# A change to a kernel

A Trainium2 kernel in raw Bass. Each change is traced through the code before it is run; then its result is given, and at the end why.

## The kernel

This version passes the check below. Parts that the changes do not touch are left out, as marked.

~~~python
import concourse.bass as bass
from concourse import mybir
from contextlib import ExitStack
INPUTS = ['x', 'src', 'dst', 'edge_attr_3', 'L0_gnn_W1', 'L0_gnn_b1', 'L0_gnn_W2',
          'L0_mix_Wq', 'L0_mix_Wk', 'L0_mix_Wv', 'L0_mix_Wo', 'L0_mix_bo', 'L0_mix_ln1_g', 'L0_mix_ln1_b',
          'L0_mix_W1', 'L0_mix_b1', 'L0_mix_W2', 'L0_mix_b2', 'L0_mix_ln2_g', 'L0_mix_ln2_b',
          'L0_ffn_gate_w', 'L0_ffn_gate_b', 'L0_ffn_w1', 'L0_ffn_b1', 'L0_ffn_w2', 'L0_ffn_b2',
          'L0_ffn_gamma', 'L0_ffn_beta']
def build(nc, x, src, dst, edge_attr, gnn_W1, gnn_b1, gnn_W2,
          Wq, Wk, Wv, Wo, bo, ln1_g, ln1_b, W1, b1, W2, b2, ln2_g, ln2_b,
          gate_w, gate_b, ew1, eb1, ew2, eb2, gamma, beta, out):
    f32, f32r, bf16, i32 = mybir.dt.float32, mybir.dt.float32r, mybir.dt.bfloat16, mybir.dt.int32
    ALU, ACT, AX = mybir.AluOpType, mybir.ActivationFunctionType, mybir.AxisListType
    ds = bass.ds
    N, D = x.shape
    T = 125
    NT = N // T
    GT = 5
    NG = NT // GT
# ... lines 20 to 29 left out
    ET = 125
# ... lines 31 to 41 left out
    EA = 3
    NE, F = ew1.shape[0], ew1.shape[2]
    NFE = F // 128
    SL = 128
    MT = (2 * N + NE * (SL - 1)) // SL
# ... lines 47 to 53 left out
    slot_in = dram("slot_in", (MT * SL, D), f32)
    slot_out = dram("slot_out", (MT * SL, D), f32)
    with ExitStack() as ctx:
        def sb(name, shape, dt=f32):
            return ctx.enter_context(nc.sbuf_tensor(name, shape, dt))
        def pb(name, shape, dt=f32):
            return ctx.enter_context(nc.psum_tensor(name, shape, dt))
        def sem(name):
            return ctx.enter_context(nc.semaphore(name))
        X = sb("X", [T, NT * D])
        agg = sb("agg", [T, NT * D])
# ... lines 65 to 83 left out
        hn = sb("hn", [T, GT, D])
        es = sb("es", [T, GT, D])
        qe = sb("qe", [T, GT, D])
        TT = sb("TT", [128, KD, GT * T])
        QT = sb("QT", [128, KD, GT * T])
        V5 = sb("V5", [T, GT, KD, 129])
# ... lines 90 to 93 left out
        mv5 = sb("mv5", [T, GT, 2])
        std5 = sb("std5", [T, GT])
        mvA = sb("mvA", [T, NT, 2])
        stdA = sb("stdA", [T, NT])
        rstd_t = sb("rstd_t", [T, NT])
        st5b = sb("st5b", [T, GT, 6])
        mv5b = sb("mv5b", [T, GT, 2])
        std5b = sb("std5b", [T, GT])
        rs5b = sb("rs5b", [T, GT])
# ... lines 103 to 176 left out
        gam_s = sb("gam_s", [T, D])
        bet_s = sb("bet_s", [T, D])
# ... lines 179 to 196 left out
        ejf = sb("ejf", [1, MT])
        ej_row = sb("ej_row", [1, MT], i32)
        pos1f = sb("pos1f", [T, NT])
# ... lines 200 to 207 stand in the diff
        W2e = [W2_s[:, NFE * i:NFE * i + NFE, :] for i in range(2)] + [
            SC[:, 2 * KD * F + NFE * D * i:2 * KD * F + NFE * D * (i + 1)].rearrange("p (c d) -> p c d", d=D) for i in range(2)]
        b1e = [sb(f"b1e{i}", [128, NFE]) for i in range(XB)]
        b2e = [sb(f"b2e{i}", [128, D])[:, :] for i in range(2)] + [eT[:, i, 0:D] for i in range(2)]
        xs = [sb(f"xs{i}", [128, D])[:, :] for i in range(2)] + [TT[:, i, 0:D] for i in range(2)]
# ... lines 213 to 218 stand in the diff
        x_in = [sem(f"x_in{i}") for i in range(NG)]
        gw_in, par_in, dst_in, br_in, late_in = sem("gw_in"), sem("par_in"), sem("dst_in"), sem("br_in"), sem("late_in")
# ... lines 221 to 227 stand in the diff
        base_step, bc_ready, bc_cp = sem("base_step"), sem("bc_ready"), sem("bc_cp")
        t_step, t_idx, rows_in, t_cast, t_T, t_cp, a_split, rounds_done = (sem(n) for n in (
            "t_step", "t_idx", "rows_in", "t_cast", "t_T", "t_cp", "a_split", "rounds_done"))
        a_out = [sem(f"a_out{i}") for i in range(2)]
        st_ready, e_done, z_done, r_done, lo_done, oh_done, s_done, acc_done = (sem(n) for n in (
            "st_ready", "e_done", "z_done", "r_done", "lo_done", "oh_done", "s_done", "acc_done"))
        g_in = [sem(f"g_in{i}") for i in range(PG * ST)]
        at_in = [sem(f"at_in{i}") for i in range(PG)]
        settle_pool, settle_dve, settle_act, settle_pe = (sem(f"settle_{n}") for n in ("pool", "dve", "act", "pe"))
        lnc_done = sem("lnc_done")
        ring_full, ring_act, row_full, row_dve = (sem(n) for n in ("ring_full", "ring_act", "row_full", "row_dve"))
        hn_done = sem("hn_done")
        wA_in, wQ_in, wF_in = sem("wA_in"), sem("wQ_in"), sem("wF_in")
        a_stat, a_aggr, a_mv, a_std, a_rstd = (sem(n) for n in ("a_stat", "a_aggr", "a_mv", "a_std", "a_rstd"))
        b_stat, b_aggr, b_std, b_rstd = (sem(n) for n in ("b_stat", "b_aggr", "b_std", "b_rstd"))
        l_init, k_max, m_new, nb_done, cd_done, m_cp, corr_done = (sem(n) for n in (
            "l_init", "k_max", "m_new", "nb_done", "cd_done", "m_cp", "corr_done"))
        cn_done, rk_done = sem("cn_done"), sem("rk_done")
        q_max, q_exp, q_sum, q_rec, q_norm = (sem(n) for n in ("q_max", "q_exp", "q_sum", "q_rec", "q_norm"))
# ... lines 247 to 253 stand in the diff
            "fi_in", "f_u", "f_stat", "f_aggr", "f_std", "f_rstd", "f_n", "out_done", "fp_cp"))
        def tile(buf, t, n=1):
            return buf[:, ds(t * D, n * D)]
        RING_GA, RING_GB = 2 * GT + 4, 3 * GT + 2 * NF
        ROW_GA, ROW_GB = GT + 2, 3 * GT
        RING_A, RING_L = NT, NG * RING_GA + 1 + NG * RING_GB
# ... lines 260 to 262 left out
        HN_L = 3 * NT
# ... lines 264 to 268 left out
        RING_B, ROW_B = RING_M + 1, ROW_M + GT + KD
# ... lines 270 to 281 left out
        def pe_edges(ge, group, s, first=False):
# ... lines 283 to 293 left out
        def dve_low(ge, s):
            for k in range(2):
                nc.vector.wait_ge(r_done, ge * 2 + (k + 1))
                nc.vector.scalar_tensor_tensor(zl[:, k, :], z[:, k, :], 0.0, zr[:, s, k, :].bitcast(f32), ALU.max, ALU.subtract).then_inc(lo_done, 1)
        def dve_acc(ge, reg):
# ... lines 299 to 301 left out
            nc.vector.tensor_tensor(part, sum_bank[0:T, 0:D], part, ALU.add).then_inc(acc_done, 1)
# ... lines 303 to 309 left out
        def dve_edges(e, ge, group, s, first=False, last=False):
# ... lines 311 to 314 left out
            for k in range(2):
# ... lines 316 to 318 left out
                nc.vector.tensor_tensor(z[:, k, :], edge_bank[k][0:ET, :],
                                        G[:, ST * s + 2 * k:ST * s + 2 * k + 2, :].rearrange("p j d -> p (j d)"),
                                        ALU.add).then_inc(z_done, 1)
# ... lines 322 to 342 left out
        def sp_attr(ge, e, s, first=False):
# ... lines 344 to 366 left out
        def dve_tables_b(r):
# ... lines 368 to 372 left out
            rows = attr_rows.rearrange("p (c e a) -> p c a e", e=ET, a=EA)
# ... lines 374 to 434 left out
        def _(sp):
# ... lines 436 to 459 left out
            sp.dma_start(gw_s[:, :, :], gate_w.rearrange("(k p) e -> p k e", p=128)).then_inc(late_in, 16)
            sp.dma_start(gb_s[:, :], gate_b.unsqueeze(0).to_broadcast([T, NE])).then_inc(late_in, 16)
            sp.dma_start(gam_s[:, :], gamma.unsqueeze(0).to_broadcast([T, D])).then_inc(late_in, 16)
            sp.dma_start(bet_s[:, :], beta.unsqueeze(0).to_broadcast([T, D])).then_inc(late_in, 16)
# ... lines 464 to 468 left out
            for i in range(8):
                sp.dma_start(slot_in.rearrange("(a i p) d -> i p a d", i=8, p=128)[i],
                             zerob[:, :].unsqueeze(1).to_broadcast([128, MT // 8, D])).then_inc(slots_zero, 16)
# ... lines 472 to 488 left out
            with sp.Fori(0, NG) as g:
                for j in range(GT):
                    sp.wait_ge(row_dve, g * GT + j + 2)
                    sp.dma_start(P_d[ds((g * GT + j) * T, T), :], es[:, j, :]).then_inc(p_out[j], 16)
            sp.wait_ge(xcopied, NT + GT)
            sp.dma_start(xn_d.rearrange("(t p) d -> p t d", p=T), X[:, :].rearrange("p (t d) -> p t d", d=D)).then_inc(xn_out, 16)
# ... lines 495 to 516 left out
            with sp.Fori(EG_LAST + 1, NEG) as g:
# ... lines 518 to 520 left out
            with sp.Fori(0, NG) as g:
                sp.wait_ge(row_dve, g * (2 * GT) + ROW_C + 1)
                sp.dma_start(es[:, :, :], xn_d[ds(g * GT * T, GT * T), :].rearrange("(t p) d -> p t d", p=T)).then_inc(c_in, 16)
                sp.dma_start(qe[:, :, :], x[ds(g * GT * T, GT * T), :].rearrange("(t p) d -> p t d", p=T)).then_inc(c_in, 16)
            def store_tile(m, s):
                sp.dma_start(slot_out[ds(m * SL, SL), :], yo[s][:, :]).then_inc(yo_out[s], 16)
            def expert_tile(m, s, first=False):
                ex = sp.value_load(ej_row[0:1, ds(m, 1)], min_val=0, max_val=NE - 1)
                if not first:
                    sp.wait_ge(row_dve, m + (ROW_E + 2 - XB))
                    store_tile(m - XB, s % 2)
                load(xs[s], slot_in[ds(m * SL, SL), :], xs_in[s])
                load(W1e[s], ew1[ds(ex, 1)].rearrange("o (k p) f -> p (o k) f", p=128), w1_in[s])
                load(b1e[s][:, :], eb1[ds(ex, 1), :].rearrange("o (p c) -> p (o c)", c=NFE), w1_in[s])
                load(W2e[s], ew2[ds(ex, 1)].rearrange("o (p c) d -> p (o c) d", c=NFE), w2_in[s])
                load(b2e[s], eb2[ds(ex, 1), :].to_broadcast([128, D]), w2_in[s])
            sp.wait_ge(r_pos, 3)
            sp.wait_ge(sc_out, 2 * NT * 16)
            for s in range(XB):
                expert_tile(s, s, first=True)
            with sp.Fori(1, MT // XB) as i:
                for s in range(XB):
                    expert_tile(i * XB + s, s)
            for s in range(XB):
                sp.wait_ge(row_dve, MT + (ROW_E + 2 - XB + s))
# ... lines 546 to 553 stand in the diff
            for t, v in ((ident, 0.0), (identb, 0.0), (headmask, 1.0), (tri, 1.0)):
                pool.memset(t[:, :], v).then_inc(cdep, 1)
            pool.memset(ones[:, :], 1.0).then_inc(consts, 1)
            pool.memset(onesb[:, :], 1.0).then_inc(consts, 1)
            pool.memset(epsc[:, :], EPS).then_inc(consts, 1)
            pool.memset(V5[:, :, :, 128:129], 1.0).then_inc(consts, 1)
# ... lines 560 to 583 left out
            pool.memset(agg[:, :], 0.0).then_inc(consts, 1)
# ... lines 585 to 588 left out
            for q in range(4):
                for j in range(3):
                    for h in range(KD):
                        o = 32 * q + 9 * j
                        pool.tensor_copy(WS[:, h, q, o:o + 9].rearrange("p (i c) -> p i c", c=EA),
                                         wparts[:, j, h, 0:EA].unsqueeze(1).to_broadcast([128, 3, EA])).then_inc(ws_done, 1)
                        pool.tensor_copy(WS[:, h, q, 32 * q + 27 + j:32 * q + 28 + j], wparts[:, j, h, EA:EA + 1]).then_inc(ws_done, 1)
            for j in range(GT):
                pool.wait_ge(p_out[j], 16 * NG + 16)
            pool.wait_ge(t_cp, 5)
            pool_edges(0)
# ... lines 600 to 637 stand in the diff
            act.sem_inc(xcopied, GT)
            act.wait_ge(wT_T, 1)
            act.activation(W1T[:, :, :].rearrange("p k d -> p (k d)"), bank[6][:, :], ACT.Copy).then_inc(wT_cp, 1)
            for i in range(2):
                act.wait_ge(wT_T, 2 + i)
                act.activation(W2T[:, 2 * i:2 * i + 2, :].rearrange("p k d -> p (k d)"), bank[7 if i == 0 else 5][:, :], ACT.Copy).then_inc(wT_cp, 1)
            def std(to, var, s):
                act.activation(to, var, ACT.Sqrt, bias=epsc[0:T, :]).then_inc(s, 1)
# ... lines 646 to 649 left out
                                         bias=shift(k), scale=gain(k))
                ins.then_inc(ring_act, 1)
            def copy_tile(u, loc, to, w, parts=128):
# ... lines 653 to 661 stand in the diff
                    act.activation(tile(X, g * GT + j), hn[:, j, :], ACT.Copy).then_inc(xcopied, 1)
                    copy_tile(g * GT + j, j, TT[:, :, j * T:(j + 1) * T], T)
            act.wait_ge(ws_done, 49)
            act.activation(Wst[:, :], bank[5][:, :].bitcast(bf16), ACT.Copy).then_inc(wT_cp, 1)
# ... lines 666 to 674 left out
            with act.Fori(0, L) as l:
                act.wait_ge(ring_act, l * RING_L + (RING_A + 1))
                act.sem_inc(settle_act, 1)
                act.activation(lnc[:, :], lnp[:, ds(l * 8, 8)], ACT.Copy).then_inc(lnc_done, 1)
                act.activation(b1c[:, :], b1_s[:, ds(l * NF, NF)], ACT.Copy).then_inc(lnc_done, 1)
                act.wait_ge(lnc_done, l * 2 + 2)
                act.sem_inc(settle_act, 1)
                def ln_col(w, k):
                    return lnc[:, 2 * w + k:2 * w + k + 1]
                act.wait_ge(a_mv, l * NG + NG)
                std(stdA[:, :], mvA[:, :, 1], a_std)
                both(l * EG_L + EG_FIRST)
                def normalised(u, loc):
                    for j in range(GT):
                        features(u + j, loc + j, j, lambda k: ln_col(0, k), lambda k: ln_col(1, k))
# ... lines 690 to 704 left out
                def q_softmax(r, n):
                    act.wait_ge(row_dve, r + GT + 1)
                    act.sem_inc(settle_act, 1)
                    act.activation(qe[:, :, :], qe[:, :, :], ACT.Exp, scale=SCALE).then_inc(q_exp, 1)
# ... lines 709 to 713 left out
                def second(g, last=False):
                    n0, u0 = l * NT + g * GT, l * RING_L + g * RING_GB + (RING_A + RING_B)
# ... lines 716 to 719 left out
                    act.wait_ge(b_aggr, n0 + GT)
# ... lines 721 to 742 left out
            with act.Fori(EG_LAST, NEG) as e:
                both(e)
            more_rounds(act, act_tables, lambda r: both(r * NEG), lambda e, ge: both(ge), lambda r: both(r * NEG + (NEG - 1)))
            with act.Fori(0, NG) as g:
# ... lines 747 to 756 left out
                std(std5[:, :], mv5[:, :, 1], c_std)
                for j in range(GT):
                    act.wait_ge(hn_done, g * GT + (HN_C + j + 1))
                    copy_tile(pt0 + 2 * GT + j, 2 * GT + j, TT[:, :, j * T:(j + 1) * T], T)
                act.activation(tile(agg, g * GT, GT), hn[:, :, :].rearrange("p j d -> p (j d)"), ACT.Copy).then_inc(c_zcp, 1)
# ... lines 762 to 771 stand in the diff
            def hidden(u, s):
                act.wait_ge(ring_full, u + 1)
# ... lines 774 to 783 left out
            with act.Fori(0, MT // XB - 1) as i:
# ... lines 785 to 788 left out
            with act.Fori(0, NG) as g:
                act.wait_ge(f_aggr, g * GT + GT)
                std(std5b[:, :], mv5b[:, :, 1], f_std)
        @block.tensor
        def _(pe):
            pe.sem_inc(s_done, 2)
            pe.sem_inc(cn_done, 1)
# ... lines 796 to 819 left out
            def tile_T(u, loc, rows, parts=T):
                to = slot(u, loc)
# ... lines 822 to 824 left out
            def row(u, loc, products, cols=D, parts=T):
                to = row_slot(u, loc)
# ... lines 827 to 830 left out
            with pe.Fori(0, NG) as g:
                for j in range(GT):
                    pe.wait_ge(hn_done, g * GT + j + 1)
# ... lines 834 to 854 left out
            with pe.Fori(0, L) as l:
# ... lines 856 to 858 left out
                def normalised(h, u, loc):
                    for j in range(GT):
                        pe.wait_ge(hn_done, h + j + 1)
                        tile_T(u + j, loc + j, hn[:, j, :])
                normalised(l * HN_L + NT, l * RING_L + RING_A, 0)
                with pe.Fori(0, NG) as g:
# ... lines 865 to 867 left out
                    for pc, (a, b) in enumerate(PC):
                        for h in range(KD):
                            loc = 2 * pc + h
                            pe.wait_ge(ring_act, u0 + 1)
                            to = slot(u0 + loc, loc)
# ... lines 873 to 879 left out
                    for pc, (a, b) in enumerate(PC):
                        for j in range(a, b):
                            loc = 4 + j
                            pe.wait_ge(ring_act, u0 + (2 * pc + 3))
                            to = slot(u0 + loc, loc)
# ... lines 885 to 888 left out
                    for pc, (a, b) in enumerate(PC):
                        to = row_slot(r0 + GT + pc, GT + pc)
# ... lines 891 to 906 left out
                to = slot(uM, 0)
# ... lines 908 to 918 left out
                def second(g, last=False):
                    n0, h0 = l * NG + g, l * HN_L + g * (2 * GT) + (2 * NT + GT)
# ... lines 921 to 935 left out
                    for f in range(NF):
                        for pc, (a, b) in enumerate(PC):
                            loc = 2 * GT + 2 * f + pc
                            pe.wait_ge(ring_act, u0 + GT + b + 1)
                            to = slot(u0 + loc, loc)
# ... lines 941 to 961 left out
            def pe_first(r):
                pe.wait_ge(t_cp, r * 5 + 5)
                pe.sem_inc(settle_pe, 1)
# ... lines 965 to 969 left out
            pe.wait_ge(late_in, 64)
            with pe.Fori(0, NG) as g:
# ... lines 972 to 981 left out
                for j in range(GT):
                    pe.wait_ge(hn_done, g * GT + (HN_C + j + 1))
# ... lines 984 to 1009 left out
            def expert_tile(m, mi, s, first=False, last=False):
                u = m * 2 + (RING_E + 1)
                pe.wait_ge(ring_act, u + 1 if first else u)
# ... lines 1013 to 1015 left out
                if not first:
# ... lines 1017 to 1021 left out
            expert_tile(0, 0, 0, first=True)
            with pe.Fori(0, MT // XB - 1) as i:
# ... lines 1024 to 1030 left out
        @block.vector
        def _(dve):
            dve.sem_inc(z_done, 4)
# ... lines 1034 to 1040 stand in the diff
            for j in range(GT):
                dve.sem_inc(p_out[j], 16)
            chain = [0]
# ... lines 1044 to 1050 left out
            dve.tensor_reduce(hl[:, 0:EC], dt, AX.X, ALU.max)
            link(dve.tensor_reduce(hl[:, EC:2 * EC], dt, AX.X, ALU.min))
            link(dve.tensor_tensor(above, hl[:, :].unsqueeze(2).to_broadcast([EP, 2 * EC, NT - 1]),
                                   thr[:, :].unsqueeze(1).to_broadcast([EP, 2 * EC, NT - 1]), ALU.is_ge))
            link(dve.tensor_reduce(hlb[:, :], above, AX.X, ALU.add))
            link(dve.scalar_tensor_tensor(hlb[:, 0:EC], hlb[:, 0:EC], 1.0, hlb[:, EC:2 * EC], ALU.add, ALU.subtract))
            dve.tensor_tensor(spread, ident[0:EP, 0:EP].unsqueeze(1).to_broadcast([EP, 2 * EC, EP]),
                              hlb[:, :].unsqueeze(2).to_broadcast([EP, 2 * EC, EP]), ALU.mult).then_inc(bc_ready, 1)
# ... lines 1059 to 1063 left out
            dve.tensor_tensor(w4r[:, :, :], w4[:, :, :], wparts[:, 0, :, :], ALU.subtract).then_inc(wparts_done, 1)
# ... lines 1065 to 1067 left out
            dve.tensor_tensor(wparts[:, 2, :, :], w4r[:, :, :], wparts[:, 1, :, :], ALU.subtract).then_inc(wparts_done, 1)
# ... lines 1069 to 1071 left out
            dve.tensor_tensor(browr[:, :], browf[:, :], bparts[:, 0, :], ALU.subtract).then_inc(brp_done, 1)
# ... lines 1073 to 1075 left out
            dve.tensor_tensor(bparts[:, 2, :], browr[:, :], bparts[:, 1, :], ALU.subtract).then_inc(brp_done, 1)
# ... lines 1077 to 1081 left out
            link(dve.tensor_tensor_scan(cum[:, :], n_bc, n_bc, 0.0, ALU.add, ALU.max))
            dve.tensor_scalar(rjunk[:, :], thr2[:, :], cum[0:1, NS - 1:NS], None, ALU.is_lt, ALU.add, accum_out=rcnt[:, :])
            link(dve.tensor_tensor(junk, n_bc, cum[:, :], ALU.subtract))
            dve.tensor_copy(rounds_i[:, :], rcnt[:, :]).then_inc(rounds_done, 1)
            link(dve.tensor_tensor(junk, junk, lo_bc, ALU.add))
            dve.memset(dg[:, NS - 1:NS], 0.0)
            link(dve.tensor_tensor(dg[:, 0:NS - 1], junk[:, 1:NS], junk[:, 0:NS - 1], ALU.subtract))
            dve_tables_a(0)
            def aggregate(s_stat, s_aggr, n, st, mv):
                for j in range(GT):
                    dve.wait_ge(s_stat, n + j + 1)
                    dve.sem_inc(settle_dve, 1)
                    dve.bn_aggr(mv[:, j, :], st[:, j, :]).then_inc(s_aggr, 1)
            def stats(rows, s_stat, s_aggr, n, st, mv):
                dve.sem_inc(settle_dve, 1)
# ... lines 1097 to 1121 stand in the diff
                dve_edges(e * PG + s, group * PG + s, group, s, first=first, last=last)
            def both(e, group, first=False, last=False):
                for s in range(PG):
                    edges(e, group, s, first=first and s == 0, last=last and s == PG - 1)
            for e in range(EG_FIRST):
                both(e, e, first=e == 0)
            dve.wait_ge(xcopied, NT + GT)
            for i in range(2):
                dve.wait_ge(a_out[i], AC // 2 * 48)
# ... lines 1131 to 1137 stand in the diff
                both(l * EG_L + EG_FIRST, l * EG_L + EG_FIRST)
                dve.memset(ctxS[:, :, :], 0.0).then_inc(l_init, 1)
# ... lines 1140 to 1149 stand in the diff
                def first(g, after):
                    eg = l * EG_L + g + (EG_FIRST + EG_A)
                    u0, r0, q0 = l * RING_L + g * RING_GA + (RING_A + GT), l * ROW_L + g * ROW_GA + ROW_A, l * (2 * NG) + g * 2
                    for pc, (a, b) in enumerate(PC):
                        for h in range(KD):
                            loc = 2 * pc + h
                            dve.wait_ge(ring_full, u0 + loc + 1)
                            dve.reduce_max(pm[:, h:h + 1], RING[loc % 3][:, 0:(b - a) * T], axis=AX.X).then_inc(k_max, 1)
# ... lines 1158 to 1162 left out
                        dve.tensor_scalar(nb[:, pc, :], mN[:, :], -SCALE, None, ALU.mult).then_inc(nb_done, 1)
                        dve.wait_ge(nb_done, q0 + pc + 1)
                        dve.scalar_tensor_tensor(cdiff[:, pc, :], mO[:, :], SCALE, nb[:, pc, :], ALU.mult, ALU.add).then_inc(cd_done, 1)
                        dve.wait_ge(cd_done, q0 + pc + 1)
                        dve.tensor_copy(mO[:, :], mN[:, :]).then_inc(m_cp, 1)
                        for j in range(a, b):
                            dve.wait_ge(row_full, r0 + j + 1)
                            dve.tensor_copy(V5[:, j, :, 0:128], ROW[j % 2][0:T, 0:D].rearrange("p (k n) -> p k n", k=KD)).then_inc(row_dve, 1)
                    edges(eg, eg, 0)
                    dve.wait_ge(row_full, r0 + GT)
                    dve.sem_inc(settle_dve, 1)
# ... lines 1174 to 1189 left out
                def queries(r, rloc, n):
                    for j in range(GT):
                        q_ps = heads(ROW[(rloc + j) % 2][0:T, 0:D])
                        dve.wait_ge(row_full, r + j + 1)
                        dve.reduce_max(qm[:, j, :], q_ps, axis=AX.X).then_inc(q_max, 1)
                        dve.wait_ge(q_max, n * GT + j + 1)
                        dve.tensor_tensor(heads(qe[:, j, :]), q_ps, per_head(qm[:, j, :]), ALU.subtract).then_inc(row_dve, 1)
                def q_softmax(n):
                    dve.wait_ge(q_exp, n + 1)
                    dve.reduce_sum(qs[:, :, :].rearrange("p j h -> p (j h)"), all_heads, axis=AX.X).then_inc(q_sum, 1)
                    dve.wait_ge(q_sum, n + 1)
                    dve.reciprocal(qr[:, :, :], qs[:, :, :]).then_inc(q_rec, 1)
                    dve.wait_ge(q_rec, n + 1)
                    dve.tensor_tensor(all_heads, all_heads, qr[:, :, :].rearrange("p j h -> p (j h)").unsqueeze(2).to_broadcast([T, GT * H, DH]),
                                      ALU.mult).then_inc(q_norm, 1)
                rM, eM = l * ROW_L + (ROW_A + ROW_M), l * EG_L + (EG_FIRST + EG_M)
                dve.wait_ge(row_dve, rM + 1)
                dve.reciprocal(rk[:, :], ctxS[:, :, 128]).then_inc(rk_done, 1)
                dve.tensor_tensor(ctxN[:, :, :], ctxS[:, :, 0:128], headmask[:, :].unsqueeze(1).to_broadcast([128, KD, 128]),
                                  ALU.mult).then_inc(cn_done, 1)
# ... lines 1210 to 1214 left out
                for h in range(KD):
                    dve.wait_ge(row_full, rM + (GT + h + 1))
                    dve.tensor_scalar(M_s[:, h, :], ROW[(GT + h) % 2][:, 0:D], rk[:, h:h + 1], None, ALU.mult).then_inc(row_dve, 1)
                def second(g, last=False):
                    n0, lg = l * NT + g * GT, l * NG + g
# ... lines 1220 to 1224 left out
                    def with_stats(write, written, s_stat, s_aggr, n, st, mv):
                        def stat(j):
                            dve.wait_ge(row_dve, written(j))
                            dve.sem_inc(settle_dve, 1)
                            dve.bn_stats(st[:, j, :], tile(X, g * GT + j)).then_inc(s_stat, 1)
# ... lines 1230 to 1235 left out
                    def residual(j, loc):
                        dve.wait_ge(row_full, r0 + loc + 1)
                        dve.tensor_tensor(tile(X, g * GT + j), ROW[loc % 2][0:T, 0:D], tile(X, g * GT + j), ALU.add).then_inc(row_dve, 1)
                    with_stats(lambda j: residual(j, j), lambda j: r0 + j + 2, b_stat, b_aggr, n0, st5b, mv5b)
                    dve.wait_ge(b_std, lg + 1)
                    dve.reciprocal(rs5b[:, :], std5b[:, :]).then_inc(b_rstd, 1)
                    dve.wait_ge(b_rstd, lg + 1)
                    dve.wait_ge(b_aggr, n0 + GT)
                    for j in range(GT):
                        dve.tensor_scalar(hn[:, j, :], tile(X, g * GT + j), mv5b[:, j, 0:1], rs5b[:, j:j + 1],
                                          ALU.subtract, ALU.mult).then_inc(hn_done, 1)
                    step(0)
                    step(1)
                    if not last:
                        dve.wait_ge(ring_full, u0 + 2 * GT)
                        dve.sem_inc(settle_dve, 1)
                        normalised(g + 1)
# ... lines 1253 to 1258 left out
                    def output(j):
                        if j % 2:
                            step(6 + j // 2)
                        if j == 1 and not last:
# ... lines 1263 to 1269 stand in the diff
            for e in range(EG_LAST, NEG):
                both(e, e, last=e == NEG - 1)
            dve_acc(NPAIR - 1, block_of(NPAIR - 1))
# ... lines 1273 to 1279 left out
            more_rounds(dve, tables, lambda r: both(0, r * NEG, first=True), lambda e, ge: both(e, ge), dve_last)
            dve.wait_ge(late_in, 64)
            with dve.Fori(0, NG) as g:
                r0 = g * (2 * GT) + ROW_C
                dve.tensor_copy(hn[:, :, :].rearrange("p j d -> p (j d)"), tile(agg, g * GT, GT)).then_inc(c_agg, 1)
# ... lines 1285 to 1290 left out
                dve.reciprocal(rn[:, :], nrm[:, :]).then_inc(c_rn, 1)
                dve.wait_ge(c_rn, g * 2 + 2)
                dve.wait_ge(c_in, g * 32 + 32)
                for j in range(GT):
                    dve.scalar_tensor_tensor(HL[:, j, :], HL[:, j, :], rn[:, j:j + 1], qe[:, j, :], ALU.mult, ALU.add).then_inc(c_y, 1)
                for j in range(GT):
                    dve.wait_ge(c_y, g * (2 * GT) + j + 1)
                    dve.tensor_tensor(tile(X, g * GT + j), HL[:, j, :], tile(X, g * GT + j), ALU.add).then_inc(c_y, 1)
# ... lines 1299 to 1301 left out
                dve.reciprocal(rs5b[:, :], std5[:, :]).then_inc(c_rstd, 1)
                dve.wait_ge(c_rstd, g + 1)
                for j in range(GT):
                    dve.tensor_scalar(hn[:, j, :], tile(X, g * GT + j), mv5[:, j, 0:1], rs5b[:, j:j + 1],
                                      ALU.subtract, ALU.mult).then_inc(hn_done, 1)
                for j in range(GT):
                    dve.wait_ge(row_full, r0 + GT + j + 1)
                    dve.tensor_tensor(LG[:, ds((g * GT + j) * NE, NE)], ROW[(GT + j) % 2][0:T, 0:NE], gb_s[:, :], ALU.add).then_inc(row_dve, 1)
# ... lines 1310 to 1328 left out
            dve.tensor_tensor(e21[:, :], m2[:, :], m1[:, :], ALU.subtract).then_inc(r_mask, 1)
            dve.tensor_tensor(mask, sel1, sel2, ALU.add).then_inc(r_mask, 1)
# ... lines 1331 to 1340 left out
            then(dve.tensor_tensor(nge, cumt[:, NT - 1, :].unsqueeze(2).to_broadcast([T, NE, NT]),
                                   thr3[:, :].unsqueeze(1).to_broadcast([T, NE, NT]), ALU.is_gt))
            then(dve.tensor_reduce(te[:, :], nge, AX.X, ALU.add))
            then(dve.tensor_tensor_scan(ce[:, :], onee[:, 0:NE], te[:, :], 0.0, ALU.mult, ALU.add))
            then(dve.tensor_tensor(ste[:, :], ce[:, :], te[:, :], ALU.subtract))
            then(dve.tensor_scalar(ste[:, :], ste[:, :], float(SL), None, ALU.mult))
            then(dve.tensor_tensor(slotp, tiles3(RING[0]), cumt, ALU.add))
            then(dve.tensor_tensor(slotp, slotp, tot, ALU.subtract))
            then(dve.tensor_tensor(slotp, slotp, per_expert(ste[:, :]), ALU.add))
            for sel, posf, pos in ((sel1, pos1f, pos1), (sel2, pos2f, pos2)):
                then(dve.tensor_tensor(rtmp, sel, slotp, ALU.mult))
                then(dve.tensor_reduce(posf[:, :], rtmp, AX.X, ALU.add))
                dve.tensor_copy(pos[:, :], posf[:, :]).then_inc(r_pos, 1)
            then(dve.tensor_tensor(ejc, ce[0:1, :].unsqueeze(1).to_broadcast([1, MT, NE]),
                                   jt[0:1, :].unsqueeze(2).to_broadcast([1, MT, NE]), ALU.is_le))
            then(dve.tensor_reduce(ejf[:, :], ejc, AX.X, ALU.add))
            dve.tensor_scalar(ej_row[:, :], ejf[:, :], float(NE - 1), None, ALU.min).then_inc(r_pos, 1)
            with dve.Fori(0, MT // XB) as i:
                for s in range(XB):
                    dve.wait_ge(row_full, i * XB + (s + ROW_E + 1))
# ... lines 1361 to 1388 stand in the diff
    from concourse.bass_utils import run_bass_kernel_spmd
    nc = bacc.Bacc("TRN2", target_bir_lowering=False, num_devices=1)
# ... lines 1391 to 1399 left out
~~~

## The check

Each version is built for the chip and then run in the instruction-level simulator with its race detector on. The run must end, and the outputs must be finite and agree with the reference within bounds. A version can fail by a data race, a semaphore race, a deadlock, NaN or inf, wrong values, a read of memory that it has not written, or a refusal by the build. The simulator fills memory that was never written with NaN and refuses most reads of bytes that still belong to an earlier tile.

## Change 1, to the kernel above

~~~diff
--- before.py
+++ after.py
@@ -200,8 +200,8 @@
         pos2f = sb("pos2f", [T, NT])
         pos1 = sb("pos1", [T, NT], i32)
         pos2 = sb("pos2", [T, NT], i32)
-        ps1 = sb("ps1", [T, GT], i32)
-        ps2 = sb("ps2", [T, GT], i32)
+        ps1, ps2 = ([sb(f"ps{k}_{i}", [T, GT], i32) for i in range(2)] for k in (1, 2))
+        ZS = [hn, V5[:, :, :, :].rearrange("p j k n -> p (j k n)")[:, 0:GT * D].rearrange("p (j d) -> p j d", d=D)]
         XB = 4
         W1e = [W1_s[:, :, F * i:F * i + F] for i in range(2)] + [
             SC[:, KD * F * i:KD * F * (i + 1)].rearrange("p (k f) -> p k f", f=F) for i in range(2)]
@@ -213,6 +213,7 @@
         xT = [sb(f"xT{i}", [128, KD, SL]) for i in range(2)]
         hT = [QT[:, i, 0:NFE * SL].rearrange("p (c n) -> p c n", n=SL) for i in range(2)]
         yo = [sb(f"yo{i}", [128, D]) for i in range(2)]
+        fo = ZS[1]
         u5 = SC[0:T, 0:GT * D].rearrange("p (j d) -> p j d", d=D)
         zerob = yo[0]
         browf, browr = (xT[i][0:2 * L, :, :].rearrange("p k n -> p (k n)") for i in range(2))
@@ -221,7 +222,7 @@
         consts, cdep, wparts_done, ws_done, wT_T, wT_cp = (sem(n) for n in ("consts", "cdep", "wparts_done", "ws_done", "wT_T", "wT_cp"))
         brp_done, brow_out, brow_z = sem("brp_done"), sem("brow_out"), sem("brow_z")
         pid_done, r_mask = sem("pid_done"), sem("r_mask")
-        pstat, paggr, pstd, prstd, xcopied = (sem(n) for n in ("pstat", "paggr", "pstd", "prstd", "xcopied"))
+        pstat, paggr, p_mv, pstd, prstd, xcopied = (sem(n) for n in ("pstat", "paggr", "p_mv", "pstd", "prstd", "xcopied"))
         p_out = [sem(f"p_out{i}") for i in range(GT)]
         xn_out, arest_out, slots_zero = sem("xn_out"), sem("arest_out"), sem("slots_zero")
         zmade = sem("zmade")
@@ -247,7 +248,7 @@
         c_in, c_agg, c_ss, c_nrm, c_rn, c_y, c_stat, c_aggr, c_std, c_rstd, c_zcp = (sem(n) for n in (
             "c_in", "c_agg", "c_ss", "c_nrm", "c_rn", "c_y", "c_stat", "c_aggr", "c_std", "c_rstd", "c_zcp"))
         r_step, r_exp, r_rank, r_pos, r_thr = (sem(n) for n in ("r_step", "r_exp", "r_rank", "r_pos", "r_thr"))
-        zs_cp, zs_free, ps_cp, sc_out = sem("zs_cp"), sem("zs_free"), sem("ps_cp"), sem("sc_out")
+        xb_done, zs_cp, zs_free, ps_cp, sc_out = sem("xb_done"), sem("zs_cp"), sem("zs_free"), sem("ps_cp"), sem("sc_out")
         xs_in, w1_in, w2_in = ([sem(f"{n}_in{i}") for i in range(XB)] for n in ("xs", "w1", "w2"))
         yo_out = [sem(f"yo_out{i}") for i in range(2)]
         fi_in, f_u, f_stat, f_aggr, f_std, f_rstd, f_n, out_done, fp_cp = (sem(n) for n in (
@@ -546,8 +547,8 @@
                 store_tile(MT - XB + s, s % 2)
             with sp.Fori(0, NG) as g:
                 for j in range(GT):
-                    sp.wait_ge(f_n, g * (4 * GT) + 4 * j + 4)
-                    sp.dma_start(out[ds((g * GT + j) * T, T), :], u5[:, j, :]).then_inc(out_done, 16)
+                    sp.wait_ge(f_n, g * (2 * GT) + (GT + j + 1))
+                    sp.dma_start(out[ds((g * GT + j) * T, T), :], fo[:, j, :]).then_inc(out_done, 16)
             sp.wait_ge(out_done, NT * 16 + 16)
         @block.gpsimd
         def _(pool):
@@ -600,38 +601,50 @@
             more_rounds(pool, pool_tables_a, pool_edges, None, lambda r: None)
             pool.wait_ge(r_pos, 2)
             pool.wait_ge(slots_zero, 8 * 16)
-            pool.sem_inc(zs_free, 1)
-            with pool.Fori(0, NG) as g:
-                pool.tensor_copy(ps1[:, :], pos1[:, ds(g * GT, GT)]).then_inc(ps_cp, 1)
-                pool.tensor_copy(ps2[:, :], pos2[:, ds(g * GT, GT)]).then_inc(ps_cp, 1)
-                v = pool.snap(g * 2 + 2)
+            pool.sem_inc(zs_free, 2)
+            def scatter(g, s, first=False):
+                for pos, to in ((pos1, ps1[s]), (pos2, ps2[s])):
+                    pool.tensor_copy(to[:, :], pos[:, ds(g * GT, GT)]).then_inc(ps_cp, 1)
+                v = pool.snap(g * 2 + 2) if not first else 2
                 pool.wait_ge(ps_cp, v)
                 pool.sem_inc(settle_pool, 1)
-                v = pool.snap(g + 1)
+                v = pool.snap(g + 1) if not first else 1
                 pool.wait_ge(zs_cp, v)
                 pool.sem_inc(settle_pool, 1)
                 for j in range(GT):
-                    for p in (ps1, ps2):
-                        pool.indirect_dma_start(slot_in[:, :], bass.IndirectOffsetOnAxis(ap=p[:, j:j + 1], axis=0),
-                                                hn[:, j, :], None).then_inc(sc_out, 16)
-                v = pool.snap(g * (2 * GT * 16) + 2 * GT * 16)
-                pool.wait_ge(sc_out, v)
-                pool.sem_inc(zs_free, 1)
+                    for to in (ps1[s], ps2[s]):
+                        pool.indirect_dma_start(slot_in[:, :], bass.IndirectOffsetOnAxis(ap=to[:, j:j + 1], axis=0),
+                                                ZS[s][:, j, :], None).then_inc(sc_out, 16)
+                if not first:
+                    v = pool.snap(g * (2 * GT * 16))
+                    pool.wait_ge(sc_out, v)
+                    pool.sem_inc(zs_free, 1)
+            scatter(0, 0, first=True)
+            with pool.Fori(0, NG // 2) as i:
+                scatter(i * 2 + 1, 1)
+                scatter(i * 2 + 2, 0)
+            pool.wait_ge(late_in, 64)
+            pool.tensor_tensor(X[:, :].rearrange("p (t d) -> p t d", d=D), X[:, :].rearrange("p (t d) -> p t d", d=D),
+                               bet_s[:, :].unsqueeze(1).to_broadcast([T, NT, D]), ALU.add).then_inc(xb_done, 1)
+            pool.wait_ge(sc_out, NT * 2 * 16)
             for s in range(2):
                 pool.wait_ge(yo_out[s], MT // 2 * 16 + 16)
             with pool.Fori(0, NG) as g:
-                v = pool.snap(g + 1)
-                pool.wait_ge(f_rstd, v)
+                v = pool.snap(g * (2 * GT) + 2)
+                pool.wait_ge(f_u, v)
                 pool.sem_inc(settle_pool, 1)
-                pool.tensor_copy(ps1[:, :], pos1[:, ds(g * GT, GT)]).then_inc(fp_cp, 1)
-                pool.tensor_copy(ps2[:, :], pos2[:, ds(g * GT, GT)]).then_inc(fp_cp, 1)
+                for pos, to in ((pos1, ps1[0]), (pos2, ps2[0])):
+                    pool.tensor_copy(to[:, :], pos[:, ds(g * GT, GT)]).then_inc(fp_cp, 1)
                 v = pool.snap(g * 2 + 2)
                 pool.wait_ge(fp_cp, v)
                 pool.sem_inc(settle_pool, 1)
                 for j in range(GT):
-                    for p, rows in ((ps1, es), (ps2, qe)):
+                    v = pool.snap(g * (2 * GT) + 2 * j + 2)
+                    pool.wait_ge(f_u, v)
+                    pool.sem_inc(settle_pool, 1)
+                    for to, rows in ((ps1[0], es), (ps2[0], qe)):
                         pool.indirect_dma_start(rows[:, j, :], None, slot_out[:, :],
-                                                bass.IndirectOffsetOnAxis(ap=p[:, j:j + 1], axis=0)).then_inc(fi_in, 16)
+                                                bass.IndirectOffsetOnAxis(ap=to[:, j:j + 1], axis=0)).then_inc(fi_in, 16)
         @block.scalar
         def _(act):
             act.sem_inc(ring_act, 1)
@@ -653,9 +666,9 @@
                 act.wait_ge(ring_full, u + 1)
                 act.activation(to, RING[loc % 3][0:parts, 0:256].rearrange("p (k n) -> p k n", k=KD)[:, :, 0:w], ACT.Copy).then_inc(ring_act, 1)
             act.wait_ge(consts, 16)
+            act.wait_ge(p_mv, NG)
+            std(stdA[:, :], mvA[:, :, 1], pstd)
             with act.Fori(0, NG) as g:
-                act.wait_ge(paggr, g * GT + GT)
-                std(std5[:, :], mv5[:, :, 1], pstd)
                 for j in range(GT):
                     act.wait_ge(hn_done, g * GT + j + 1)
                     act.sem_inc(settle_act, 1)
@@ -762,10 +775,14 @@
             act.wait_ge(r_mask, 1)
             act.activation(e21[:, :], e21[:, :], ACT.Exp).then_inc(r_exp, 1)
             act.wait_ge(c_zcp, NG)
-            with act.Fori(0, NG) as g:
+            def staged(g, s):
                 act.wait_ge(zs_free, g + 1)
                 act.sem_inc(settle_act, 1)
-                act.activation(hn[:, :, :].rearrange("p j d -> p (j d)"), tile(agg, g * GT, GT), ACT.Copy).then_inc(zs_cp, 1)
+                act.activation(ZS[s][:, :, :].rearrange("p j d -> p (j d)"), tile(agg, g * GT, GT), ACT.Copy).then_inc(zs_cp, 1)
+            with act.Fori(0, NG // 2) as i:
+                for s in range(2):
+                    staged(i * 2 + s, s)
+            staged(NG - 1, 0)
             def slots_T(u, s):
                 act.wait_ge(ring_full, u + 1)
                 act.activation(xT[s][:, :, :], RING[0][:, 0:KD * SL].rearrange("p (k n) -> p k n", k=KD), ACT.Copy).then_inc(ring_act, 1)
@@ -1034,7 +1051,7 @@
             dve.sem_inc(acc_done, 1)
             dve.sem_inc(lo_done, 2)
             dve.sem_inc(row_dve, 1)
-            dve.sem_inc(f_rstd, 1)
+            dve.sem_inc(f_u, 2 * GT)
             dve.sem_inc(out_done, 16)
             for i in range(2):
                 dve.sem_inc(yo_out[i], 16)
@@ -1097,25 +1114,36 @@
                 for j in range(GT):
                     dve.bn_stats(st[:, j, :], rows(j)).then_inc(s_stat, 1)
                 aggregate(s_stat, s_aggr, n, st, mv)
-            def keep_stats(g, l):
-                dve.wait_ge(a_aggr, l * NT + g * GT + GT)
-                dve.sem_inc(settle_dve, 1)
-                dve.tensor_copy(mvA[:, ds(g * GT, GT), :], mv5[:, :, :]).then_inc(a_mv, 1)
             for g in range(NG):
                 dve.wait_ge(x_in[g], 16)
+            def keep_stats(g, n, s_aggr, s_mv):
+                dve.wait_ge(s_aggr, n + GT)
+                dve.sem_inc(settle_dve, 1)
+                dve.tensor_copy(mvA[:, ds(g * GT, GT), :], mv5[:, :, :]).then_inc(s_mv, 1)
             with dve.Fori(0, NG) as g:
                 stats(lambda j: tile(X, g * GT + j), pstat, paggr, g * GT, st5, mv5)
-                dve.wait_ge(pstd, g + 1)
-                dve.reciprocal(rs5b[:, :], std5[:, :]).then_inc(prstd, 1)
-                dve.wait_ge(prstd, g + 1)
-                for j in range(GT):
-                    dve.wait_ge(xcopied, g * GT + j + 1)
-                    dve.tensor_scalar(hn[:, j, :], tile(X, g * GT + j), mv5[:, j, 0:1], rs5b[:, j:j + 1],
+                keep_stats(g, g * GT, paggr, p_mv)
+            dve.wait_ge(pstd, 1)
+            dve.reciprocal(rstd_t[:, :], stdA[:, :]).then_inc(prstd, 1)
+            dve.wait_ge(prstd, 1)
+            dve.sem_inc(settle_dve, 1)
+            def normalised(g):
+                for j in range(GT):
+                    dve.tensor_scalar(hn[:, j, :], tile(X, g * GT + j), mvA[:, ds(g * GT + j, 1), 0], rstd_t[:, ds(g * GT + j, 1)],
                                       ALU.subtract, ALU.mult).then_inc(hn_done, 1)
-                for j in range(GT):
+            def projections(g, js):
+                for j in js:
                     dve.wait_ge(row_full, g * GT + j + 1)
                     dve.wait_ge(p_out[j], g * 16 + 16)
                     dve.tensor_copy(es[:, j, :], ROW[j % 2][0:T, 0:D]).then_inc(row_dve, 1)
+            normalised(0)
+            with dve.Fori(0, NG - 1) as g:
+                projections(g, (0, 1))
+                dve.wait_ge(xcopied, g * GT + 2 * GT)
+                dve.sem_inc(settle_dve, 1)
+                normalised(g + 1)
+                projections(g, (2, 3, 4))
+            projections(NG - 1, range(GT))
             dve_tables_b(0)
             dve.wait_ge(t_cp, 5)
             def edges(e, group, s, first=False, last=False):
@@ -1131,7 +1159,7 @@
             dve.wait_ge(xn_out, 16)
             with dve.Fori(0, NG) as g:
                 stats(lambda j: tile(X, g * GT + j), a_stat, a_aggr, g * GT, st5, mv5)
-                keep_stats(g, 0)
+                keep_stats(g, g * GT, a_aggr, a_mv)
             with dve.Fori(0, L) as l:
                 dve.wait_ge(a_std, l + 1)
                 dve.reciprocal(rstd_t[:, :], stdA[:, :]).then_inc(a_rstd, 1)
@@ -1140,10 +1168,6 @@
                 dve.memset(mO[:, :], LOW).then_inc(l_init, 1)
                 dve.wait_ge(a_rstd, l + 1)
                 dve.sem_inc(settle_dve, 1)
-                def normalised(g):
-                    for j in range(GT):
-                        dve.tensor_scalar(hn[:, j, :], tile(X, g * GT + j), mvA[:, ds(g * GT + j, 1), 0], rstd_t[:, ds(g * GT + j, 1)],
-                                          ALU.subtract, ALU.mult).then_inc(hn_done, 1)
                 normalised(0)
                 dve.wait_ge(l_init, l * 2 + 2)
                 dve.sem_inc(settle_dve, 1)
@@ -1263,7 +1287,7 @@
                             q_softmax(lg + 1)
                         residual(j, rF + j)
                     with_stats(output, lambda j: r0 + rF + j + 2, a_stat, a_aggr, n0 + NT, st5, mv5)
-                    keep_stats(g, l + 1)
+                    keep_stats(g, n0 + NT, a_aggr, a_mv)
                 with dve.Fori(0, NG - 1) as g:
                     second(g)
                 second(NG - 1, last=True)
@@ -1361,28 +1385,27 @@
                     dve.wait_ge(w2_in[s], i * 32 + 32)
                     dve.wait_ge(yo_out[s % 2], i * (XB // 2 * 16) + (s // 2 * 16 + 16))
                     dve.tensor_tensor(yo[s % 2][:, :], ROW[s % 2][:, 0:D], b2e[s], ALU.add).then_inc(row_dve, 1)
+            dve.wait_ge(xb_done, 1)
             with dve.Fori(0, NG) as g:
                 dve.wait_ge(fi_in, g * (2 * GT * 16) + 2 * GT * 16)
-                dve.wait_ge(out_done, g * (GT * 16) + 16)
                 for j in range(GT):
                     dve.scalar_tensor_tensor(u5[:, j, :], es[:, j, :], w1t[:, ds(g * GT + j, 1)], tile(agg, g * GT + j), ALU.mult, ALU.add).then_inc(f_u, 1)
-                for j in range(GT):
-                    dve.wait_ge(f_u, g * (2 * GT) + j + 1)
+                    dve.wait_ge(f_u, g * (2 * GT) + 2 * GT + 2 * j + 1)
+                    dve.sem_inc(settle_dve, 1)
                     dve.scalar_tensor_tensor(u5[:, j, :], qe[:, j, :], w2t[:, ds(g * GT + j, 1)], u5[:, j, :], ALU.mult, ALU.add).then_inc(f_u, 1)
-                dve.wait_ge(f_u, g * (2 * GT) + 2 * GT)
+                dve.wait_ge(f_u, g * (2 * GT) + 4 * GT)
                 stats(lambda j: u5[:, j, :], f_stat, f_aggr, g * GT, st5b, mv5b)
                 dve.wait_ge(f_std, g + 1)
                 dve.reciprocal(rs5b[:, :], std5b[:, :]).then_inc(f_rstd, 1)
-                dve.wait_ge(f_rstd, g + 2)
+                dve.wait_ge(f_rstd, g + 1)
                 dve.wait_ge(f_aggr, g * GT + GT)
-                for j in range(GT):
-                    dve.tensor_scalar(u5[:, j, :], u5[:, j, :], mv5b[:, j, 0:1], rs5b[:, j:j + 1], ALU.subtract, ALU.mult).then_inc(f_n, 1)
-                    dve.wait_ge(f_n, g * (4 * GT) + 4 * j + 1)
-                    dve.tensor_tensor(u5[:, j, :], u5[:, j, :], gam_s[:, :], ALU.mult).then_inc(f_n, 1)
-                    dve.wait_ge(f_n, g * (4 * GT) + 4 * j + 2)
-                    dve.tensor_tensor(u5[:, j, :], u5[:, j, :], bet_s[:, :], ALU.add).then_inc(f_n, 1)
-                    dve.wait_ge(f_n, g * (4 * GT) + 4 * j + 3)
-                    dve.tensor_tensor(u5[:, j, :], u5[:, j, :], tile(X, g * GT + j), ALU.add).then_inc(f_n, 1)
+                dve.wait_ge(out_done, g * (GT * 16) + 16)
+                for j in range(GT):
+                    dve.scalar_tensor_tensor(u5[:, j, :], u5[:, j, :], mv5b[:, j, 0:1], gam_s[:, :], ALU.subtract, ALU.mult).then_inc(f_n, 1)
+                for j in range(GT):
+                    dve.wait_ge(f_n, g * (2 * GT) + j + 1)
+                    dve.sem_inc(settle_dve, 1)
+                    dve.scalar_tensor_tensor(fo[:, j, :], u5[:, j, :], rs5b[:, j:j + 1], tile(X, g * GT + j), ALU.mult, ALU.add).then_inc(f_n, 1)
 def kernel(**inputs):
     import numpy as np
     import concourse.bacc as bacc
~~~

### Trace

1. Hunks, in order.
 - `ps1`, `ps2` become pairs. `ZS = [hn, V5 view]`, and `fo = ZS[1]`. New semaphores are `p_mv` and `xb_done`.
 - SP output loop: waits `f_n` at 10 per group and stores `fo`.
 - Pool: scatter is double-buffered over `ps*[s]`, `ZS[s]`, `zs_free` and `sc_out`. Beta is added into `X`. Gathers are gated on `f_u`.
 - Act: one Sqrt over `mvA` before the prologue; `staged(g, s)` alternates buffers.
 - DVE: `f_u` seeded with 10 in place of `f_rstd` 1; `keep_stats` generalised; prologue pipelined through `mvA`/`rstd_t`; final norm folded into two fused operations.

2. `ZS[1]` shape. V5 is `[T, GT, KD, 129]`. The ROW copy `"p (k n) -> p k n"` into 128-wide columns gives D = KD*128, and the expert transpose buffer holds KD*SL columns, consistent with KD = 2 and D = 256. One partition holds 5*2*129 = 1290 floats, and the view takes 1280. The view stays inside the tensor. The overwritten ones columns matter only to the attention layers, which precede `r_pos`. The space growth is two small int32 tiles.

3. Group coverage. `scatter(0,0)` plus pairs (1,2), (3,4)... covers 0..NG-1 exactly when NG is odd; `staged` pairs plus `staged(NG-1, 0)` needs the same. NG comes from inputs that are not printed. MT = (2N+127·NE)//128 must divide by 8 for the `slot_in` rearrange; NG = 5 with NE = 8 gives (6250+1016)//128 = 56, which fits. No parity fault can be asserted.

4. Prologue statistics. `stats` then `keep_stats(g, g*GT, paggr, p_mv)`: it waits for `paggr` 5, 10, ..., copies mv5 into mvA, and increments `p_mv`. Act waits `p_mv >= NG`, writes stdA, and `pstd` becomes 1; DVE waits 1, takes the reciprocal, and waits `prstd` 1. mvA, stdA and rstd_t are each written before their first read. The later `keep_stats` bases are g*GT and n0+NT, with +GT inside: the same numbers as the old `l*NT + g*GT + GT`.

5. Prologue hn reuse. Does `normalised(g+1)` overwrite hn early? `xcopied` starts at GT by `act.sem_inc(xcopied, GT)`; group g brings it to 10+5g, and the wait is `g*GT + 2*GT`. So Act's five reads are done. PE's reads are covered if its transposes precede the row products of that group, since matmuls complete in program order and `row_full` g*5+2 has been seen. The printed `pe.Fori` opens with the hn_done loop; the rest of its body is left out, so nothing is held against it. Rows 0..4 are still drained in order, so `row_dve` and `p_out` counts are unchanged.

6. Scatter, by hand. Pool does `sem_inc(zs_free, 2)`. Act stages group 0 into hn (needs 1) and group 1 into V5 (needs 2); `zs_cp` reaches 2. Pool `scatter(0,0,first=True)` issues 10 indirect DMAs, each `.then_inc(sc_out, 16)`, and skips its wait. Then i = 0: `scatter(1,1)` copies ps*[1], waits `ps_cp >= 4` and `zs_cp >= 2`, and issues 10 more DMAs on the same `sc_out`. Only then comes `v = g*(2*GT*16)` = 160 and `pool.wait_ge(sc_out, 160)`.

7. Does 160 mean that group 0 is finished? Twenty DMAs may be outstanding then, able to give 320 in all. The threshold is a partial total, and the +1s of group 1's DMAs count towards it just as group 0's do. The Trainium skill, on the DMA page, says that each of up to 16 engines posts its own increment independently, and that with two DMAs in flight on one semaphore a wait for the earlier one's total can pass on the later one's early completions; it asks for one semaphore per in-flight slot. Issue from one Pool queue does not repair this: nothing orders DMAs across the 16 engines. No other wait lies between group 0's issue and this point that demands its completion.

8. What follows the wait? `zs_free` goes to 3; Act's `staged(2, 0)` waits for 3 and overwrites hn, still possibly read by group 0's scatters. Pool's `scatter(2, 0)` overwrites ps1[0] and ps2[0], their offsets. At g = 2 the wait is for 320 with up to 480 issued: the same ambiguity. The removed code waited `g*160 + 160` after each group, the full total, so no later group could contribute. The neighbouring multi-slot streams `a_out[i]`, `g_in[i]`, `yo_out[i]`, `xs_in[s]` each have a semaphore per slot; `sc_out` does not.

9. Last trip: `staged(NG-1,0)` needs `zs_free >= NG`; the seed 2 plus NG-2 increments from groups 1..NG-2 suffices, and group NG-1 adds one more. No deadlock. The later `sc_out` waits for NT*32 are full totals, hence sound.

10. Beta on Pool. It reads and writes X in SBUF and reads `bet_s` broadcast after `late_in >= 64`, legal for GpSimd. X's group-phase writes precede `r_pos`, and DVE waits `xb_done` before reading X again.

11. Gathers. `f_u` is seeded at 10. Group 0 passes at 2..10. Group 1 row j waits 10+2j+2, which DVE's second operation of group 0 row j reaches. DVE's own wait 10g+10+2j+1 matches the first operation. `fi_in` is waited at full group totals, and group g+1 gathers issue only after DVE passed that wait. No ambiguity here.

12. Final norm. (u−mean)·gamma, then ·rstd + (X+beta) is the old formula. `f_n` runs 10 per group: DVE waits 10g+j+1, SP waits 10g+5+j+1. `fo` is rewritten only after `out_done >= 80g+16`, with a seed of 16: full totals again. The scatters out of ZS[1] ended before the gathers began.

13. The fault is `wait_ge(sc_out, g*160)` with the next group's DMAs in flight on the same semaphore. It stands in every run from the first loop trip. The ambiguous wait itself comes first; the overwrite of hn or ps*[0] is its consequence and could alternatively be reported as a data race. Forecast: a semaphore race on `sc_out`.

Verdict before the run: it fails with a semaphore race (chance of passing: 8 in 100).

### Result

The version failed with a semaphore race.

~~~text
SemaphoreRace: Pool (I-1518) waits for semaphore $223 sc_out >= 160, which can be met by Pool (I-1428) (incremented it to 16), Pool (I-1431) (incremented it to 32), Pool (I-1434) (incremented it to 48), Pool (I-1437) (incremented it to 64), Pool (I-1440) (incremented it to 80), Pool (I-1443) (incremented it to 96), Pool (I-1446) (incremented it to 112), Pool (I-1449) (incremented it to 128), Pool (I-1452) (incremented it to 144), Pool (I-1455) (incremented it to 160) and also by Pool (I-1487) (incremented it to 176), Pool (I-1490) (incremented it to 192), Pool (I-1493) (incremented it to 208), Pool (I-1496) (incremented it to 224), Pool (I-1499) (incremented it to 240), Pool (I-1502) (incremented it to 256), Pool (I-1505) (incremented it to 272), Pool (I-1508) (incremented it to 288), Pool (I-1511) (incremented it to 304), Pool (I-1514) (incremented it to 320): on hardware the wait may p
~~~

## Trying a fix

Step 7 found it: wait I-1518, `sc_out >= 160`, can be met by group 0's I-1428 to I-1455 or by group 1's I-1487 to I-1514; the message is cut. Each slot needs its own count; the SP and Pool total waits must follow it.

~~~diff
--- before.py
+++ after.py
@@ -249,5 +249,6 @@
             "c_in", "c_agg", "c_ss", "c_nrm", "c_rn", "c_y", "c_stat", "c_aggr", "c_std", "c_rstd", "c_zcp"))
         r_step, r_exp, r_rank, r_pos, r_thr = (sem(n) for n in ("r_step", "r_exp", "r_rank", "r_pos", "r_thr"))
-        xb_done, zs_cp, zs_free, ps_cp, sc_out = sem("xb_done"), sem("zs_cp"), sem("zs_free"), sem("ps_cp"), sem("sc_out")
+        xb_done, zs_cp, zs_free, ps_cp = sem("xb_done"), sem("zs_cp"), sem("zs_free"), sem("ps_cp")
+        sc_out = [sem(f"sc_out{i}") for i in range(2)]
         xs_in, w1_in, w2_in = ([sem(f"{n}_in{i}") for i in range(XB)] for n in ("xs", "w1", "w2"))
         yo_out = [sem(f"yo_out{i}") for i in range(2)]
@@ -537,5 +538,6 @@
                 load(b2e[s], eb2[ds(ex, 1), :].to_broadcast([128, D]), w2_in[s])
             sp.wait_ge(r_pos, 3)
-            sp.wait_ge(sc_out, 2 * NT * 16)
+            for s in range(2):
+                sp.wait_ge(sc_out[s], (NG // 2 + 1 - s) * (2 * GT * 16))
             for s in range(XB):
                 expert_tile(s, s, first=True)
@@ -603,5 +605,5 @@
             pool.wait_ge(slots_zero, 8 * 16)
             pool.sem_inc(zs_free, 2)
-            def scatter(g, s, first=False):
+            def scatter(g, s, i=0, first=False):
                 for pos, to in ((pos1, ps1[s]), (pos2, ps2[s])):
                     pool.tensor_copy(to[:, :], pos[:, ds(g * GT, GT)]).then_inc(ps_cp, 1)
@@ -615,17 +617,18 @@
                     for to in (ps1[s], ps2[s]):
                         pool.indirect_dma_start(slot_in[:, :], bass.IndirectOffsetOnAxis(ap=to[:, j:j + 1], axis=0),
-                                                ZS[s][:, j, :], None).then_inc(sc_out, 16)
+                                                ZS[s][:, j, :], None).then_inc(sc_out[s], 16)
                 if not first:
-                    v = pool.snap(g * (2 * GT * 16))
-                    pool.wait_ge(sc_out, v)
+                    v = pool.snap(i * (2 * GT * 16) + 2 * GT * 16)
+                    pool.wait_ge(sc_out[1 - s], v)
                     pool.sem_inc(zs_free, 1)
             scatter(0, 0, first=True)
             with pool.Fori(0, NG // 2) as i:
-                scatter(i * 2 + 1, 1)
-                scatter(i * 2 + 2, 0)
+                scatter(i * 2 + 1, 1, i)
+                scatter(i * 2 + 2, 0, i)
             pool.wait_ge(late_in, 64)
             pool.tensor_tensor(X[:, :].rearrange("p (t d) -> p t d", d=D), X[:, :].rearrange("p (t d) -> p t d", d=D),
                                bet_s[:, :].unsqueeze(1).to_broadcast([T, NT, D]), ALU.add).then_inc(xb_done, 1)
-            pool.wait_ge(sc_out, NT * 2 * 16)
+            for s in range(2):
+                pool.wait_ge(sc_out[s], (NG // 2 + 1 - s) * (2 * GT * 16))
             for s in range(2):
                 pool.wait_ge(yo_out[s], MT // 2 * 16 + 16)
~~~

In trip `i`, each wait is on the other slot's semaphore at `(i + 1) * 160`, everything issued there so far; that slot is issued again only after the wait. The totals assume odd NG, as the loops already do. Risks are one more semaphore near the limit, a left-out use of `sc_out`, and a later fault in the V5 reuse, the beta addition or the final norm that the first race hid. The counts check by hand, so a pass is likely. Chance of passing: 80 in 100.

The patched version failed with a data race.

~~~text
RaceCondition: Single-core race (core 0)
WRITE(hid) without proper synchronization with prior op READ(hid) which is DVE instruction #3557, but this WRITE is only synchronized with DVE instructions through #3556.
Prior Instruction I-9416 : DVE TensorScalarPtr out=[dt.float32@V5_set:[[1290, 125], [1, 256]]] in=[dt.float32@hid_set:[[5000, 125], [1, 256]], dt.float32@rs5b_set:[[5, 125], [1, 1]], dt.float32@X_set:R[DVE_tmp_9417][[6400, 125], [1, 256]]] op0=AluOpType.mult reverse0=False op1=AluOpType.add reverse1=False apply_transpose=False is_tensor_scalar_addr=False is_scalar_tensor_tensor=True is_tensor_tensor_scan=False negate_second_output=False  update:S[f_n]++1
[cut]
~~~

### A second try, on top of the first

The first race, on `sc_out`, is gone; another that it hid now shows. In the final norm, I-9416, DVE #3557, writes `fo` in V5_set and reads `u5` in `hid`. The message is cut before naming the writer; likely it is the next group's first `scalar_tensor_tensor`, into `u5[:, j, :]`. DVE's last `f_n` wait in a group is `g * (2 * GT) + 5`, which covers only the gamma pass, likely ending at #3556. The removed code stored `u5` itself, so waiting for `out_done` before writing `u5` ordered those writes. The change moved that wait below them. A repair must wait for all ten `f_n` increments before the next group. The group's end serves `u5`, `mv5b` and `rs5b` together.

~~~diff
--- before.py
+++ after.py
@@ -1410,4 +1410,6 @@
                     dve.sem_inc(settle_dve, 1)
                     dve.scalar_tensor_tensor(fo[:, j, :], u5[:, j, :], rs5b[:, j:j + 1], tile(X, g * GT + j), ALU.mult, ALU.add).then_inc(f_n, 1)
+                dve.wait_ge(f_n, g * (2 * GT) + 2 * GT)
+                dve.sem_inc(settle_dve, 1)
 def kernel(**inputs):
     import numpy as np
~~~

Each group adds ten to `f_n`, so the new wait at `g * 10 + 10` is a full total of increments DVE has already issued: it cannot deadlock, and the next group's increments come after it. All reads of `u5` and `rs5b` are then complete before those buffers are rewritten. No semaphore or space is added. The remaining risk is a later fault in the output loop, or wrong values, that this race hid. Chance of passing: 87 in 100.

The patched version passed the check.

The run confirms that both races are gone and the outputs agree; the patched version was not run on a chip. It cures both faults. The price is overlap: DVE finishes each group's last pass before starting the next group, and waits after the last group too. No run tested the `sc_out` hunks one by one. The second message is cut before the writer, so that the writer is the next group's first write into `u5` is inferred; the link from `SC` to `hid` is in left-out lines too. The pass after adding that one wait bears the inference out. The second try's "must wait for all ten" is stricter than needed: any wait before the first rewrite of `u5` that orders the last pass's reads before the rewrites serves, such as the `out_done` wait in its old place. Only `u5` lacked a wait: the `g * (2 * GT) + 5` wait covered the gamma pass's reads of `mv5b`, and the next group's `f_u` waits, which count DVE operations issued after the last pass, come before `rs5b` is rewritten.

## Why change 1 failed

The rule comes from the message and from the Trainium skill's DMA page: a DMA's 16 increments arrive separately from independent engines, so a wait for the earlier group's total can be met by the later group's increments; the page asks for one semaphore per in-flight slot. The earlier kernel was protected by waiting for `g * (2 * GT * 16) + 2 * GT * 16` straight after each group, when nothing later had been issued.

A chip could be harmed too (not run): an early pass lets Act overwrite `hn` and Pool overwrite `ps1[0]`/`ps2[0]` while group 0's scatters still use them.

The second fault has its own rule, from its message: in the check, a compute instruction's rewrite of a buffer needs a wait that covers its last read, by counting that read or something ordered after it, on the same engine too, where an explicit drain serves as well.

The trace in hindsight. Steps 6 and 7 decided the first fault. Recounted: 320 waited for against 480 issued at g = 2, `zs_free` reaching NG, the `f_u` seed of 10, MT = 56 for NG = 5 and the NE = 8 that step 3 assumes. Step 3 could not see NG; the second message gives `X` rows of 6400 floats, which at D = 256 is NT = 25 and NG = 5, odd, so that doubt is settled. Step 5's claim about PE's reads of `hn` rested on left-out lines. The buffer overwrite in step 8 is the consequence of the early wait, and the first message does not reach it. Step 12 checked when `fo` is rewritten and counted `f_n` rightly, but did not ask what orders the next group's writes of `u5` after the last pass's reads; the second race lay there.

To carry over. When a change lets the next group's DMAs be issued before the wait for the previous group, compare the wait's threshold with everything issued on that semaphore by then; if more has been issued, and the extra increments are ordered neither after the wait nor after the increments it counts, use a semaphore per slot or wait for the full total issued. When a change moves a wait or gives a result a new buffer, look again for what orders the next rewrite of the old buffer after its last read.
